# A change to a kernel

A Trainium2 kernel in Tile. Each change is traced through the code before it is run; then its result is given, and at the end why.

## The inputs

The reference program's inputs, by name, type and shape:

~~~text
x: float32 [2, 1024, 256]
ctx_1024: float32 [2, 77, 256]
fside_1x16xSxS2_0: float32 [1, 16, 1024, 77]
mask_Bx1x1xS2_ff0: float32 [2, 1, 1, 77]
L0_attn_Wq: float32 [256, 256]
L0_attn_Wk: float32 [256, 256]
L0_attn_Wv: float32 [256, 256]
L0_attn_Wff: float32 [256, 256]
L0_attn_bff: float32 [256]
L0_xattn_Wq: float32 [256, 1024]
L0_xattn_Wk: float32 [256, 1024]
L0_xattn_Wv: float32 [256, 1024]
L0_xattn_Wo: float32 [1024, 256]
L0_xattn_bo: float32 [256]
L0_ffn_ln_g: float32 [256]
L0_ffn_ln_b: float32 [256]
L0_ffn_attn_w: float32 [256, 256]
L0_ffn_attn_b: float32 [256]
L0_ffn_gate_w: float32 [256, 8]
L0_ffn_w1: float32 [8, 256, 1024]
L0_ffn_b1: float32 [8, 1024]
L0_ffn_w2: float32 [8, 1024, 256]
L0_ffn_b2: float32 [8, 256]
L0_ffn_next_w: float32 [256, 256]
L0_ffn_next_b: float32 [256]
L1_attn_adj_rows: int32 [32768]
L1_attn_adj_cols: int32 [32768]
L1_attn_adj_vals: float32 [32768]
L1_attn_wq: float32 [256, 64]
L1_attn_wk: float32 [256, 64]
L1_attn_wv_w: float32 [256, 256]
L1_attn_wv_b: float32 [256]
L1_attn_qkv_w: float32 [256, 1536]
L1_attn_out_w: float32 [512, 256]
L1_attn_out_b: float32 [256]
L1_attn_conv_w: float32 [8, 1, 33, 1]
L1_xattn_Wq: float32 [256, 1024]
L1_xattn_Wk: float32 [256, 1024]
L1_xattn_Wv: float32 [256, 1024]
L1_xattn_Wo: float32 [1024, 256]
L1_ffn_Wg: float32 [8, 256, 256]
L1_ffn_Wu: float32 [8, 256, 256]
L1_ffn_Wd: float32 [8, 256, 256]
L1_ffn_Wr: float32 [256, 8]
L1_ffn_temperature: float32 [1]
~~~

## The kernel

This version passes the check below. Parts that the changes do not touch are left out, as marked.

~~~python
import math
from contextlib import ExitStack
import concourse.bass as bass
import concourse.tile as tile
from concourse import bass_isa, mybir
from concourse._compat import with_exitstack
from concourse.masks import make_identity
F32 = mybir.dt.float32
F32R = mybir.dt.float32r
BF16 = mybir.dt.bfloat16
I32 = mybir.dt.int32
AF = mybir.ActivationFunctionType
ALU = mybir.AluOpType
AX = mybir.AxisListType
P = 128
B = 2
S = 1024
D = 256
NB = S // P
NT = B * NB
KV = 77
EPS = 1e-5
@with_exitstack
def decoder(ctx: ExitStack, tc: tile.TileContext, a: dict, out: bass.AP):
    nc = tc.nc
    V, SC, G, PE = nc.vector, nc.scalar, nc.gpsimd, nc.tensor
    const = ctx.enter_context(tc.tile_pool(name="const", bufs=1))
    small = ctx.enter_context(tc.tile_pool(name="small", bufs=2))
    xp = ctx.enter_context(tc.tile_pool(name="x", bufs=1))
    dram = ctx.enter_context(tc.tile_pool(name="scratch", bufs=1, space=bass.MemoryType.DRAM))
    pool = {}
    def open_pools(st, w=5, xt=4):
# ... lines 33 to 38 stand in the diff
        return pool["ps"].tile([P, 1024], F32, tag="big", name=name, bufs=3)
    def acc(name):
        return pool["ps"].tile([P, 512], F32, tag="acc", name=name, bufs=2)
# ... lines 42 to 47 stand in the diff
        t = pool["w"].tile([P, 2048], F32, tag="w", name=name)
        t = t[:, : c * n].rearrange("p (c n) -> p c n", c=c)
        nc.sync.dma_start(t, src.rearrange("(c p) n -> p c n", p=P))
        return t
    def load(name, src, pool=None, dtype=F32):
        t = (pool or const).tile(list(src.shape), dtype, tag=name, name=name, bufs=1)
        nc.sync.dma_start(t, src)
        return t
    def load_rows(name, src, pool=None):
        t = (pool or const).tile([P, src.shape[1]], F32, tag=name, name=name, bufs=1)
        nc.sync.dma_start(t, src.to_broadcast([P, src.shape[1]]))
        return t
    turn = [0]
    def evac(dst, src, scale=None, eng=None):
        if eng is None:
            turn[0] ^= 1
            eng = "s" if turn[0] else "v"
        if eng == "s":
            if scale is None:
                SC.copy(dst, src)
            else:
                SC.activation(dst, src, AF.Copy, scale=scale)
        elif scale is None:
            V.tensor_copy(dst, src)
        else:
            V.tensor_scalar_mul(dst, src, scale)
    def mm(o, lhsT, rhs, first=True, last=True):
        PE.matmul(o, lhsT=lhsT, rhs=rhs, start=first, stop=last)
    def mm3(o, l, r, first=True, last=True):
        mm(o, l[0], r[0], first, False)
        mm(o, l[0], r[1], False, False)
        mm(o, l[1], r[0], False, last)
    def cut(t, *idx):
        return t[0][idx], t[1][idx]
    def parts(pool, shape, tag, bufs=None):
        return tuple(
            pool.tile(shape, F32R, tag=tag + e, name=tag + e, bufs=bufs) for e in ("_hi", "_lo")
        )
    def bc(t, shape):
        return t.unsqueeze(2).to_broadcast(shape)
    ident = const.tile([P, P], F32, name="ident")
# ... lines 89 to 91 left out
    for t in range(NT):
        xt = xall[:, t, :]
        (nc.sync if t % 2 == 0 else nc.gpsimd).dma_start(xt, a["x"][t * P : (t + 1) * P, :])
        x.append(xt)
    def transposed(tiles, tag, pool, post=None):
        r = pool.tile([P, 2, S], F32, tag=tag, name=tag)
        for n in range(2):
            p = big("tr")
            p3 = p.rearrange("p (c n) -> p c n", c=2)
# ... lines 101 to 110 left out
    def transposed2(tiles, dst):
        for n in range(4):
            p = acc("tr")
            p3 = p.rearrange("p (c n) -> p c n", c=2)
# ... lines 115 to 122 left out
    def turn_tiles(tiles, dst):
        p = misc("tr")
        p3 = p.rearrange("p (c n) -> p c n", c=2)
        for i in range(2):
            for c in range(2):
                PE.transpose(p3[:, c, i * P : (i + 1) * P], tiles[i][:, c * P : (c + 1) * P], ident)
        split_psum(dst, p3)
    def split(dst, src):
        V.tensor_copy(dst[0], src)
        G.tensor_tensor(dst[1], src, dst[0], op=ALU.subtract)
    def split_psum(dst, src, scale=1.0):
        if scale == 1.0:
            SC.copy(dst[0], src)
            V.tensor_tensor(dst[1], src, dst[0], op=ALU.subtract)
        else:
            SC.activation(dst[0], src, AF.Copy, scale=scale)
            V.scalar_tensor_tensor(
                dst[1], src, scale, dst[0].bitcast(F32), op0=ALU.mult, op1=ALU.subtract
            )
    def x_transposed():
        return [transposed(x[b * NB : (b + 1) * NB], "xT", pool["xT"]) for b in range(B)]
# ... lines 144 to 148 left out
            st = small.tile([P, 6], F32, tag="st", name="st", bufs=4)
# ... lines 150 to 161 left out
    def add_rows(row):
        for t in range(NT):
            G.tensor_tensor(x[t], x[t], row, op=ALU.add)
# ... lines 165 to 176 left out
    def project_heads(name, w, cols, xT, pool, scale=None, bufs=2, add=None):
# ... lines 178 to 188 left out
        V.tensor_reduce(minus_max, s, axis=AX.X, op=ALU.max, negate=True)
# ... lines 190 to 201 left out
                pt = pool.tile([P, 2, 512], F32, tag="pt", name="pt", bufs=3)
                SC.activation(pt.rearrange("p i n -> p (i n)"), st, AF.Exp)
                flush()
                def values(o=o, pt=pt, s=s, ch=ch):
                    for i in range(2):
                        j = 2 * s + i
                        mm(o[: v(j).shape[1], :], v(j), pt[:, i, :], j == 0, j == NB - 1)
                    if s == NB // 2 - 1:
                        finish(o, ch)
# ... lines 211 to 213 left out
        after = None
# ... lines 215 to 234 left out
        for qt in range(NB):
            PE.transpose(p[:, qt * P : (qt + 1) * P], nm[:, qt, :], ident)
        return p
    def self_attention():
        HD = 16
        with ExitStack() as st:
# ... lines 241 to 252 left out
            zero = pp.tile([2, S], F32, name="zero", bufs=1)
# ... lines 254 to 330 left out
                nm = pp.tile([P, 32], F32, tag="nm", name="nm")
# ... lines 332 to 344 left out
            def values(b, g, i):
                q, k, v = qs[i], ks[i], vs[b]
                before = None
                acc_ = None
                def product(ch, kt, es):
# ... lines 350 to 354 left out
                    if kt == NB - 1:
# ... lines 356 to 360 left out
                        p4 = p.rearrange("p (t s e) -> p t s e", t=4, s=4)
# ... lines 362 to 371 left out
                for ch in range(2):
                    for kt in range(NB):
                        es = []
# ... lines 375 to 383 left out
                        before = (ch, kt, es)
                product(*before)
            def finish(b):
                oT = parts(pp, [P, 2, S], "xT", 1)
# ... lines 388 to 417 left out
            for i, (b, g) in enumerate(groups):
                if i == 0:
                    for _ in side:
                        pass
                    add_rows(bff)
                    stacks(1, *groups[1])
                nxt = maxima((i + 1) % 2) if i + 1 < len(groups) else iter(())
                for n, _ in enumerate(values(b, g, i % 2)):
# ... lines 426 to 428 left out
                        next(side, None)
                for _ in nxt:
                    pass
                if i + 2 < len(groups):
                    stacks(i % 2, *groups[i + 2])
                if i == 3:
# ... lines 435 to 504 stand in the diff
                V.tensor_tensor(
                    dst4, src, bias[:, hs, :].rearrange("p (k h) j -> p k h j", k=2), op=ALU.add
                )
# ... lines 508 to 594 stand in the diff
                cols = slice(u * 256, (u + 1) * 256)
                raw = pp.tile([P, 4, 2, 256], F32, tag="raw", name="raw", bufs=1)
                for k, n in enumerate(("Wq", "Wk", "Wv")):
                    nc.sync.dma_start(
                        raw[:, k, :, :], a["L0_xattn_" + n][:, cols].rearrange("(c p) n -> p c n", p=P)
                    )
                nc.sync.dma_start(raw[:, 3, :, :], a["L0_xattn_Wo"][cols, :].rearrange("(c p) n -> p c n", p=P))
                wt = parts(pp, [P, 3, 2, 256], "wt", 1)
                wo = parts(pp, [P, 2, 256], "wo", 2)
                for k in range(3):
                    split(cut(wt, slice(None), k), raw[:, k, :, :])
                split(wo, raw[:, 3, :, :])
                yield
                v = pp.tile([P, NB, 256], F32, tag="v", name="v")
                for j in range(4):
                    p = misc("v")
                    for i in range(2):
                        for c in range(2):
                            mm3(
# ... lines 614 to 659 left out
            scale = 0.125
            ready = {}
            def prepare():
                for b in range(B):
# ... lines 664 to 666 left out
                    for u in range(4):
# ... lines 668 to 670 left out
                        wt, wo, v = r
# ... lines 672 to 684 left out
            def scores(i):
                b, r, ch, qt, h = units[i]
                qa, ka, kl, wo, v = need((b, r))
                if (b, r, ch) not in chunks:
                    chunks[b, r, ch] = (
                        small.tile([P, 2, 2], F32, tag="z", name="z", bufs=4),
                        pp.tile([P, 2, NB, QW], F32, tag="pT", name="pT"),
                    )
                z, pT = chunks[b, r, ch]
                qs = slice(ch * QW + qt * P, ch * QW + (qt + 1) * P)
                mine = slice(h * 64, h * 64 + 64)
                s = pool["ps"].tile([P, S], F32, tag="s", name="s", bufs=2)
                for n in range(2):
                    ns = slice(n * 512, (n + 1) * 512)
                    mm(s[:, ns], qa[h][:, qs], ka[h][:, ns], True, False)
                for n in range(2):
                    ns = slice(n * 512, (n + 1) * 512)
                    mm(s[:, ns], qa[h][mine, qs], kl[mine, ns], False, True)
                nm = small.tile([P, 1], F32, tag="nm", name="nm", bufs=4)
                V.tensor_reduce(nm, s, axis=AX.X, op=ALU.max, negate=True)
                e = pp.tile([P, S], F32, tag="e", name="e", bufs=3)
                SC.activation(e, s, AF.Exp, bias=nm, accum_out=z[:, qt, h : h + 1])
                return e
# ... lines 708 to 711 left out
                    t = pool["ps"].tile([P, 4, P], F32, tag="t", name="t", bufs=2)
# ... lines 713 to 723 left out
                o = pool["ps"].tile([P, 512], F32, tag="o", name="o", bufs=1)
# ... lines 725 to 740 left out
                of = pp.tile([P, QW], F32, tag="of", name="of")
# ... lines 742 to 777 left out
    def positional_experts():
        E, FC = 8, 8
        with ExitStack() as st:
# ... lines 781 to 792 left out
            xT = x_transposed()
            xa = p3.tile([P, 2, B, S], F32, tag="xa", name="xa", bufs=1)
# ... lines 795 to 829 left out
            def hidden(e):
# ... lines 831 to 833 left out
                for g in range(2):
                    p = big("h")
                    p4 = p.rearrange("p (f b n) -> p f b n", f=4, b=B)
                    for i in range(4):
# ... lines 838 to 846 left out
                        SC.activation(
# ... lines 848 to 850 left out
                            bias=b1[:, e * FC + f : e * FC + f + 1],
                        )
                return e, h, w2
            def result(e, h, w2):
                y = p3.tile([P, 2, B, P], F32, tag="y", name="y")
                p = acc("y")
                p4 = p.rearrange("p (d b n) -> p d b n", d=2, b=B)
# ... lines 858 to 866 left out
                for dc in range(2):
                    V.tensor_scalar_add(
                        y[:, dc, :, :], p4[:, dc, :, :], b2[:, e * 2 + dc : e * 2 + dc + 1]
                    )
                for b in range(B):
                    t = b * NB + e
                    q = acc("nx")
                    for c in range(2):
                        mm(q[:, :D], y[:, c, b, :], nw[:, c, :], c == 0, c == 1)
                    g = p3.tile([P, D], F32, tag="g", name="g", bufs=3)
                    V.tensor_tensor(g, q[:, :D], nb, op=ALU.add)
                    SC.activation(g, g, AF.Gelu)
                    V.tensor_tensor(x[t], x[t], g, op=ALU.add)
            before = None
            for e in range(E):
                now = hidden(e)
                if before is not None:
                    result(*before)
# ... lines 885 to 923 stand in the diff
                band = load("band", a["L1_attn_band"], pn)
                xm = pn.tile([P, 2, B, LM], F32, name="xm", bufs=1)
                for b in range(B):
                    V.tensor_reduce(
                        xm[:, :, b, :],
                        xT[b].rearrange("p c (m l) -> p c m l", l=S // LM),
                        axis=AX.X,
                        op=ALU.add,
                    )
                qbd = []
                for b in range(B):
                    q = pn.tile([P, NP, P], F32, tag=f"qbd{b}", name=f"qbd{b}", bufs=1)
                    G.memset(q, 0.0)
                    qbd.append(q)
                kbd = pn.tile([P, NP, P], F32, name="kbd", bufs=1)
                G.memset(kbd, 0.0)
                kl = pn.tile([P, NP, B, LM], F32, name="kl", bufs=1)
                pq, pk = acc("ql"), acc("kl")
# ... lines 942 to 970 left out
                p3 = p.rearrange("p (g m) -> p g m", m=LM)
# ... lines 972 to 974 left out
                s8 = small.tile([P, 16], F32, tag="sm", name="s8")
# ... lines 976 to 1064 left out
                    t = small.tile([P, 16], F32, tag="sm", name="t1")
# ... lines 1066 to 1076 left out
                def landmarks_on_tokens(pr, k):
# ... lines 1078 to 1080 left out
                    nm = small.tile([P, 1], F32, tag="nm", name="nm3", bufs=4)
                    tot = small.tile([P, 4], F32, tag="tot", name="tot3", bufs=3)
# ... lines 1083 to 1101 left out
                for pr in range(NP):
                    cols = slice(pr * P, (pr + 1) * P)
# ... lines 1104 to 1114 left out
                for pr in range(NP):
# ... lines 1116 to 1120 left out
                    parts = []
# ... lines 1122 to 1143 left out
            pb = st.enter_context(tc.tile_pool(name="enc", bufs=2))
# ... lines 1145 to 1151 left out
            for i in range(NB):
                p = acc("xg")
                for pr in range(NP):
                    mm(p[:, :D], outT[:, pr, i * P : (i + 1) * P], wo[:, pr, :], pr == 0, pr == NP - 1)
                V.tensor_tensor(enc[:, 1, i, :], p[:, :D], ob, op=ALU.add)
                V.tensor_tensor(enc[:, 0, i, :], enc[:, 1, i, :], x[i], op=ALU.add)
                G.tensor_tensor(enc[:, 1, i, :], enc[:, 1, i, :], x[NB + i], op=ALU.add)
            encT = transposed([enc[:, 0, i, :] for i in range(NB)], "xT", pool["xT"])
            p = big("qk")
# ... lines 1161 to 1164 left out
                        wqk[:, c, :],
                        encT[:, c, n * 512 : (n + 1) * 512],
                        c == 0,
                        c == 1,
                    )
            qd = pb.tile([64, S], F32, name="qd", bufs=1)
# ... lines 1171 to 1184 stand in the diff
                    p = acc("val")
# ... lines 1186 to 1231 stand in the diff
            SC.activation(al, al, AF.Exp, bias=r2)
            V.tensor_reduce(r3, al, axis=AX.X, op=ALU.add)
            G.partition_all_reduce(r4, r3, P, bass_isa.ReduceOp.add)
            V.reciprocal(r4, r4)
            V.tensor_scalar_mul(al, al, r4)
            V.tensor_scalar_mul(nal, al, -1.0)
            for b in range(B):
                for i in range(NB):
                    t = b * NB + i
                    w = pb.tile([P, D], F32, tag="wei", name="wei")
                    y = pb.tile([P, D], F32, tag="y", name="y")
                    SC.activation(w, val[:, b, i, :], AF.Sigmoid, scale=nal[:, i : i + 1])
                    SC.activation(w, w, AF.Square)
                    V.scalar_tensor_tensor(
                        y, val[:, b, i, :], al[:, i : i + 1], enc[:, b, i, :], op0=ALU.mult, op1=ALU.subtract
                    )
                    V.tensor_tensor(y, y, w, op=ALU.mult)
# ... lines 1249 to 1291 stand in the diff
        E = 8
        C = 1.0 / math.e
        LO = 0.5 - math.log(4.0 / 3.0)
        HI = 0.5
        with ExitStack() as st:
            open_pools(st)
            p6 = st.enter_context(tc.tile_pool(name="re", bufs=2))
            wr = p6.tile([P, 2, E], F32, name="wr", bufs=1)
            nc.sync.dma_start(wr, a["L1_ffn_Wr"].rearrange("(c p) n -> p c n", p=P))
            tmp = load_rows("tmp", a["L1_ffn_temperature"], p6)
            xT = [parts(p6, [P, 2, S], f"xT{b}", bufs=1) for b in range(B)]
            for b in range(B):
                transposed2(x[b * NB : (b + 1) * NB], xT[b])
            wr2 = parts(p6, [P, 2, E], "wr2", bufs=1)
            V.tensor_copy(wr2[0], wr)
            V.tensor_tensor(wr2[1], wr, wr2[0], op=ALU.subtract)
            def e3(name):
                return p6.tile([P, NT, E], F32, name=name, tag=name, bufs=1)
            def e2(name):
# ... lines 1311 to 1338 left out
            G.iota(
                down_, pattern=[[-1, E]], base=E, channel_multiplier=0, allow_small_or_imprecise_dtypes=True
# ... lines 1341 to 1397 left out
            def back(e, wt, n, h2):
                for i in range(4):
                    t = n * 4 + i
                    p = bank("eo")
                    for ic in range(2):
                        mm3(
                            p[:, :D],
                            cut(h2, slice(None), ic, slice(i * P, (i + 1) * P)),
                            cut(wt, slice(None), 2, ic),
# ... lines 1407 to 1409 left out
                    V.scalar_tensor_tensor(
                        x[t], p[:, :D], w[:, t, e : e + 1], x[t], op0=ALU.mult, op1=ALU.add
# ... lines 1412 to 1414 left out
            before = None
            for e in range(E):
                wt = weights(e)
                for n in range(4):
                    now = front(e, wt, n)
                    if before is not None:
                        back(*before)
# ... lines 1422 to 1431 stand in the diff
def _layout(i):
    import numpy as np
    def by_partition(v):
        return v.reshape(-1, P).T
    conv = i["L1_attn_conv_w"].reshape(8, 33)
    band = np.zeros((P, 8, 160), conv.dtype)
    for p in range(P):
        band[p, :, p : p + 33] = conv[:, ::-1]
    r = {
        "x": i["x"].reshape(B * S, D),
# ... lines 1442 to 1447 stand in the diff
        "L0_attn_WffT": i["L0_attn_Wff"].T,
        "L0_attn_bff": i["L0_attn_bff"].reshape(1, D),
        "L0_xattn_bo": i["L0_xattn_bo"].reshape(1, D),
        "L0_xattn_bo2": by_partition(i["L0_xattn_bo"]),
        "L0_ffn_ln_g": by_partition(i["L0_ffn_ln_g"]),
        "L0_ffn_ln_b": by_partition(i["L0_ffn_ln_b"]),
# ... lines 1454 to 1456 left out
        "L0_ffn_next_b": i["L0_ffn_next_b"].reshape(1, D),
        "L1_attn_adj_rows": i["L1_attn_adj_rows"].reshape(P, 256),
        "L1_attn_adj_cols": i["L1_attn_adj_cols"].reshape(P, 256),
        "L1_attn_adj_vals": i["L1_attn_adj_vals"].reshape(P, 256),
        "L1_attn_wqk": np.concatenate([i["L1_attn_wq"], i["L1_attn_wk"]], axis=1),
        "L1_attn_wv_b": i["L1_attn_wv_b"].reshape(1, D),
        "L1_attn_out_b": i["L1_attn_out_b"].reshape(1, D),
        "L1_attn_band": band,
        "L1_ffn_temperature": i["L1_ffn_temperature"].reshape(1, 1),
# ... lines 1466 to 1472 stand in the diff
    return {k: np.ascontiguousarray(v) for k, v in r.items()}
def kernel(**inputs):
    import concourse.bacc as _bacc
    import numpy as _np
    from concourse.bass_utils import run_bass_kernel_spmd as _run
    arrays = _layout({k: _np.asarray(v) for k, v in inputs.items()})
    nc = _bacc.Bacc("TRN2", target_bir_lowering=False, num_devices=1)
# ... lines 1480 to 1483 left out
    out = nc.dram_tensor("out_x", (B * S, D), F32, kind="ExternalOutput").ap()
# ... lines 1485 to 1487 left out
    return r.results[0]["out_x"].reshape(B, S, D)
~~~

## The check

Each version is built for the chip and then run in the instruction-level simulator with its race detector on. The run must end, and the outputs must be finite and agree with the reference within bounds. A version can fail by a data race, a semaphore race, a deadlock, NaN or inf, wrong values, a read of memory that it has not written, or a refusal by the build. The simulator fills memory that was never written with NaN and refuses most reads of bytes that still belong to an earlier tile. Tile gives a tile its slot at its first write; tiles of one tag take their slots in the order in which the code first writes them, while other ready work may be reordered; a deadlock over slots is found when the kernel is built.

## Change 1, to the kernel above

~~~diff
--- before.py
+++ after.py
@@ -33,6 +33,7 @@
         pool["ps"] = st.enter_context(tc.tile_pool(name="ps", bufs=2, space=bass.MemoryType.PSUM))
         if w:
             pool["w"] = st.enter_context(tc.tile_pool(name="w", bufs=w))
+        pool["legacy"] = xt > 0
         if xt:
             pool["xT"] = st.enter_context(tc.tile_pool(name="xT", bufs=xt))
     def big(name):
@@ -42,6 +43,8 @@
     def bank(name):
         return pool["ps"].tile([P, 512], F32, tag="big", name=name, bufs=3)
     def misc(name):
+        if pool["legacy"]:
+            return acc(name)
         return pool["ps"].tile([P, 512], F32, tag="misc", name=name, bufs=1)
     def wtile(name, src):
         c, n = src.shape[0] // P, src.shape[1]
@@ -435,70 +438,107 @@
                     side = finish(0)
             for _ in finish(1):
                 pass
-    def context_kv(wk, wv, ctxT, pool):
-        kbd, v77 = [], []
-        for b in range(B):
-            k = pool.tile([P, 8, 2, KV], F32, tag=f"kbd{b}", name=f"kbd{b}", bufs=1)
-            G.memset(k, 0.0)
-            kbd.append(k)
+    C = 16 * KV
+    NC = -(-C // P)
+    def context_weights(pp, nm, scale):
+        gd = [[dram.tile([P, 2, C], F32, name=f"{nm}g{b}{i}") for i in range(2)] for b in range(B)]
+        ud = [[dram.tile([C, D], F32, name=f"{nm}u{b}{i}") for i in range(2)] for b in range(B)]
+        ctxT = pp.tile([P, 2, B * KV], F32, tag="ctxT", name="ctxT", bufs=1)
+        nc.sync.dma_start(ctxT, a["ctxT"].rearrange("(c p) n -> p c n", p=P))
         for pr in range(8):
-            p = acc("kc")
-            for c in range(2):
-                mm(p[:, : B * KV], wk[:, c, pr * P : (pr + 1) * P], ctxT[:, c, :], c == 0, c == 1)
-            for b in range(B):
-                for h in range(2):
-                    rows = slice(h * 64, h * 64 + 64)
-                    evac(kbd[b][rows, pr, h, :], p[rows, b * KV : (b + 1) * KV])
-        for b in range(B):
-            p = big("vc")
-            for n in range(2):
+            cols = slice(pr * P, (pr + 1) * P)
+            w = pp.tile([P, 4, 256], F32, tag="cw", name="cw")
+            nc.sync.dma_start(w[:, 0, :], a[nm + "_WqT"][cols, :])
+            for i, n in ((1, "_Wk"), (2, "_Wv")):
+                nc.sync.dma_start(
+                    w[:, i, :].rearrange("p (c n) -> p c n", c=2),
+                    a[nm + n][:, cols].rearrange("(c p) n -> p c n", p=P),
+                )
+            nc.sync.dma_start(w[:, 3, :], a[nm + "_Wo"][cols, :])
+            p = misc("ck")
+            for i in range(2):
                 for c in range(2):
                     mm(
-                        p[:KV, n * 512 : (n + 1) * 512],
-                        ctxT[:, c, b * KV : (b + 1) * KV],
-                        wv[:, c, n * 512 : (n + 1) * 512],
+                        p[:, i * 256 : i * 256 + B * KV],
+                        w[:, 1 + i, c * P : (c + 1) * P],
+                        ctxT[:, c, :],
                         c == 0,
                         c == 1,
                     )
-            vv = pool.tile([KV, 8, 2, P], F32, tag=f"v77{b}", name=f"v77{b}", bufs=1)
-            G.memset(vv, 0.0)
-            p4 = p[:KV, :].rearrange("p (r h e) -> p r h e", r=8, h=2)
+            kv = pp.tile([P, 2, B * KV], F32, tag="ckv", name="ckv")
+            SC.copy(kv, p.rearrange("p (i n) -> p i n", i=2)[:, :, : B * KV])
+            yield
+            g = pp.tile([P, 2, B, 2, KV], F32, tag="cg", name="cg", bufs=1)
             for h in range(2):
-                evac(vv[:, :, h, h * 64 : h * 64 + 64], p4[:, :, h, :])
-            v77.append(vv)
-        return kbd, v77
-    def context_q(wq, xTb, n, pool, scale=None):
-        q = pool.tile([P, 8, 512], F32, tag="qc", name="qc")
-        for g in range(4):
-            p = big("qc")
-            for i in range(2):
-                pr = g * 2 + i
+                r = slice(h * 64, h * 64 + 64)
+                p = misc("cg")
                 for c in range(2):
-                    mm(
-                        p[:, i * 512 : (i + 1) * 512],
-                        wq[:, c, pr * P : (pr + 1) * P],
-                        xTb[:, c, n * 512 : (n + 1) * 512],
-                        c == 0,
-                        c == 1,
-                    )
-            evac(q[:, g * 2 : g * 2 + 2, :].rearrange("p i n -> p (i n)"), p, scale)
-        return q
-    def context_scores(q, qt, kbd, pool, bias=None):
-        pr_ = pool.tile([P, 16, KV], F32, tag="pc", name="pc")
+                    mm(p[:, c * 256 : c * 256 + B * KV], w[r, 0, c * P : (c + 1) * P], kv[r, 0, :])
+                SC.activation(
+                    g[:, :, :, h, :],
+                    p.rearrange("p (c n) -> p c n", c=2)[:, :, : B * KV].rearrange("p c (b n) -> p c b n", b=B),
+                    AF.Copy,
+                    scale=scale,
+                )
+                yield
+            gh = parts(pp, [P, 2, B, 2, KV], "cgp", 1)
+            SC.copy(gh[0], g)
+            G.tensor_tensor(gh[1], g, gh[0], op=ALU.subtract)
+            for b in range(B):
+                for i in range(2):
+                    nc.sync.dma_start(
+                        gd[b][i][:, :, pr * 2 * KV : (pr + 1) * 2 * KV],
+                        gh[i].bitcast(F32)[:, :, b, :, :].rearrange("p c h n -> p c (h n)"),
+                    )
+            u = pp.tile([KV, B, 2, D], F32, tag="cu", name="cu", bufs=1)
+            for h in range(2):
+                r = slice(h * 64, h * 64 + 64)
+                p = misc("cu")
+                for b in range(B):
+                    mm(p[:KV, b * D : (b + 1) * D], kv[r, 1, b * KV : (b + 1) * KV], w[r, 3, :])
+                SC.copy(u[:, :, h, :], p[:KV, :].rearrange("p (b n) -> p b n", b=B))
+                yield
+            uh = parts(pp, [KV, B, 2, D], "cup", 1)
+            SC.copy(uh[0], u)
+            G.tensor_tensor(uh[1], u, uh[0], op=ALU.subtract)
+            for b in range(B):
+                for i in range(2):
+                    nc.sync.dma_start(
+                        ud[b][i][pr * 2 * KV : (pr + 1) * 2 * KV, :].rearrange("(h j) n -> j h n", h=2),
+                        uh[i].bitcast(F32)[:, b, :, :],
+                    )
+            yield
+        yield gd, ud
+    def context_load(pp, saved, b):
+        g = parts(pp, [P, 2, C], f"g{b}", 1)
+        u = parts(pp, [P, NC, D], f"u{b}", 1)
+        for i in range(2):
+            nc.sync.dma_start(g[i].bitcast(F32), saved[0][b][i])
+            n = C // P
+            nc.sync.dma_start(
+                u[i].bitcast(F32)[:, :n, :], saved[1][b][i][: n * P, :].rearrange("(c p) n -> p c n", p=P)
+            )
+            nc.sync.dma_start(u[i].bitcast(F32)[: C - n * P, n, :], saved[1][b][i][n * P :, :])
+        return g, u
+    def context_scores(pp, xT, i, g, bias=None):
+        e = pp.tile([P, 16, KV], F32, tag="ce", name="ce", bufs=3)
         mx = small.tile([P, 16], F32, tag="mx", name="mx")
         for half in range(2):
-            s = big("sc")
-            s2 = s.rearrange("p (k n) -> p k n", k=2)
-            for i in range(4):
-                mm(
-                    s2[:, i // 2, (i % 2) * 2 * KV : (i % 2 + 1) * 2 * KV],
-                    q[:, half * 4 + i, qt * P : (qt + 1) * P],
-                    kbd[:, half * 4 + i, :, :].rearrange("p h j -> p (h j)"),
-                )
+            s = pool["ps"].tile([P, 2, 512], F32, tag="s", name="s", bufs=2)
+            for c in range(2):
+                for k in range(3):
+                    for q in range(2):
+                        o = (half * 2 + q) * 4 * KV
+                        mm(
+                            s[:, q, : 4 * KV],
+                            xT[k // 2][:, c, i * P : (i + 1) * P],
+                            g[k % 2][:, c, o : o + 4 * KV],
+                            c == 0 and k == 0,
+                            c == 1 and k == 2,
+                        )
             hs = slice(half * 8, half * 8 + 8)
-            dst = pr_[:, hs, :]
-            src = s2[:, :, : 4 * KV].rearrange("p k (h j) -> p k h j", h=4)
-            dst4 = dst.rearrange("p (k h) j -> p k h j", k=2)
+            src = s[:, :, : 4 * KV].rearrange("p k (h j) -> p k h j", h=4)
+            dst4 = e[:, hs, :].rearrange("p (k h) j -> p k h j", k=2)
             m = mx[:, hs]
             m4 = m.rearrange("p (k h) -> p k h", k=2).unsqueeze(3).to_broadcast([P, 2, 4, KV])
             if bias is not None:
@@ -508,87 +548,79 @@
                 src = dst4
             V.tensor_reduce(m, src, axis=AX.X, op=ALU.max)
             V.tensor_tensor(dst4, src, m4, op=ALU.subtract)
-        SC.activation(pr_, pr_, AF.Exp)
+        SC.activation(e, e, AF.Exp)
         sm = small.tile([P, 16], F32, tag="sm", name="sm")
-        V.tensor_reduce(sm, pr_, axis=AX.X, op=ALU.add)
+        V.tensor_reduce(sm, e, axis=AX.X, op=ALU.add)
         V.reciprocal(sm, sm)
-        G.tensor_tensor(pr_, pr_, bc(sm, [P, 16, KV]), op=ALU.mult)
-        return pr_
-    def context_values(pr_, v77, dst, pool):
-        for half in range(2):
-            t = big("pcT")
-            for i in range(8):
-                PE.transpose(t[:KV, i * P : (i + 1) * P], pr_[:, half * 8 + i, :], ident)
-            pt = pool.tile([KV, 8, P], F32, tag="pct", name="pct")
-            for h, eng in ((0, "v"), (1, "s")):
-                evac(
-                    pt[:, h * 4 : (h + 1) * 4, :].rearrange("p j n -> p (j n)"),
-                    t[:KV, h * 512 : (h + 1) * 512],
-                    eng=eng,
-                )
-            o = acc("oc")
-            for i in range(8):
-                pr, h = half * 4 + i // 2, i % 2
-                mm(o[:, (i // 2) * P : (i // 2 + 1) * P], v77[:, pr, h, :], pt[:, i, :], h == 0, h == 1)
-            evac(dst[:, half * 4 : half * 4 + 4, :], o.rearrange("p (i n) -> p i n", i=4), eng="s")
-    def cross_attention():
-        scale = 0.125
-        o1T = []
+        G.tensor_tensor(e, e, bc(sm, [P, 16, KV]), op=ALU.mult)
+        return e
+    def context_values(pp, e, u):
+        ef = e.rearrange("p h j -> p (h j)")
+        eT = parts(pp, [P, NC, P], "ceT")
+        for n in range(0, NC, 4):
+            t = pool["ps"].tile([P, 4, P], F32, tag="t", name="t", bufs=2)
+            m = min(4, NC - n)
+            full = sum((n + j + 1) * P <= C for j in range(m))
+            for j in range(m):
+                w = min(P, C - (n + j) * P)
+                PE.transpose(t[:w, j, :], ef[:, (n + j) * P : (n + j) * P + w], ident)
+            split_psum(cut(eT, slice(None), slice(n, n + full)), t[:, :full, :])
+            if full < m:
+                w = C % P
+                split_psum(cut(eT, slice(0, w), n + full), t[:w, full, :])
+        o = pool["ps"].tile([P, 512], F32, tag="o", name="o", bufs=1)
+        for c in range(NC):
+            w = min(P, C - c * P)
+            mm3(o[:, :D], cut(eT, slice(0, w), c), cut(u, slice(0, w), c), c == 0, c == NC - 1)
+        return o[:, :D]
+    def first_attention(saved):
+        out = []
         with ExitStack() as st:
-            open_pools(st)
-            xT = x_transposed()
-            wq = wtile("xwq", a["L0_xattn_Wq"])
-            wk = wtile("xwk", a["L0_xattn_Wk"])
-            wv = wtile("xwv", a["L0_xattn_Wv"])
-            wo = wtile("xwo", a["L0_xattn_Wo"])
-            pc = st.enter_context(tc.tile_pool(name="xa", bufs=2))
-            bo = load("bo", a["L0_xattn_bo2"], pc)
-            ctxT = pc.tile([P, 2, B * KV], F32, tag="ctxT", name="ctxT", bufs=1)
-            nc.sync.dma_start(ctxT, a["ctxT"].rearrange("(c p) n -> p c n", p=P))
-            kbd, v77 = context_kv(wk, wv, ctxT, pc)
+            open_pools(st, 0, 0)
+            pp = st.enter_context(tc.tile_pool(name="xa", bufs=2))
+            bor = load_rows("bor", a["L0_xattn_bo"], pp)
+            if saved is None:
+                for saved in context_weights(pp, "L0_xattn", 0.125):
+                    pass
             for b in range(B):
-                r = pool["xT"].tile([P, 2, S], F32, tag="xT", name="o1T")
-                o1T.append(r)
-                for n in range(2):
-                    q = context_q(wq, xT[b], n, pc, scale)
-                    oT = pc.tile([P, 8, 512], F32, tag="ocT", name="ocT", bufs=1)
-                    before = None
-                    for qt in range(5):
-                        pr_ = context_scores(q, qt, kbd[b], pc) if qt < 4 else None
-                        if before is not None:
-                            context_values(before, v77[b], oT[:, :, (qt - 1) * P : qt * P], pc)
-                        before = pr_
-                    for dc in range(2):
-                        p = acc("o1")
-                        for i in range(8):
-                            mm(p, wo[:, i, dc * P : (dc + 1) * P], oT[:, i, :], i == 0, i == 7)
-                        V.scalar_tensor_tensor(
-                            r[:, dc, n * 512 : (n + 1) * 512],
-                            p,
-                            bo[:, dc : dc + 1],
-                            xT[b][:, dc, n * 512 : (n + 1) * 512],
-                            op0=ALU.add,
-                            op1=ALU.add,
-                        )
-            saved = []
-            for b in range(B):
-                saved.append([])
-                for k, src in enumerate((o1T[b], xT[b])):
-                    t = parts(pc, [P, 2, S], "sp", 1)
-                    V.tensor_copy(t[0], src)
-                    V.tensor_tensor(t[1], src, t[0], op=ALU.subtract)
+                g, u = context_load(pp, saved, b)
+                xT = parts(pp, [P, 2, S], "xT", 1)
+                oT = parts(pp, [P, 2, S], "oT", 1)
+                for n in range(4):
+                    turn_tiles(
+                        x[b * NB + 2 * n : b * NB + 2 * n + 2],
+                        cut(xT, slice(None), slice(None), slice(n * 256, n * 256 + 256)),
+                    )
+                before = None
+                o1 = None
+                for i in range(NB + 1):
+                    now = context_scores(pp, xT, i, g) if i < NB else None
+                    if i < NB:
+                        G.tensor_tensor(x[b * NB + i], x[b * NB + i], bor, op=ALU.add)
+                    if before is not None:
+                        p = context_values(pp, before, u)
+                        j = i - 1
+                        if j % 2 == 0:
+                            o1 = pp.tile([P, 2, D], F32, tag="o1", name="o1")
+                        V.tensor_tensor(o1[:, j % 2, :], p, x[b * NB + j], op=ALU.add)
+                        if j % 2 == 1:
+                            turn_tiles(
+                                [o1[:, 0, :], o1[:, 1, :]],
+                                cut(oT, slice(None), slice(None), slice((j - 1) * P, (j + 1) * P)),
+                            )
+                    before = now
+                out.append([])
+                for k, t in enumerate((oT, xT)):
                     for i in range(2):
                         d = dram.tile([P, 2, S], F32, name=f"save{b}{k}{i}")
                         nc.sync.dma_start(d, t[i].bitcast(F32))
-                        saved[b].append(d)
-        return saved
+                        out[b].append(d)
+        return out
     def second_attention(saved):
         QW = 256
         with ExitStack() as st:
             open_pools(st, 0, 0)
             pp = st.enter_context(tc.tile_pool(name="xb", bufs=2))
-            bor = load_rows("bor", a["L0_xattn_bo"], pp)
-            add_rows(bor)
             o2 = parts(pp, [P, 2, S], "o2", 1)
             x2 = parts(pp, [P, 2, S], "x2", 1)
             def quarter(u, b):
@@ -885,39 +917,100 @@
                 before = now
             result(*before)
             norm(range(NT))
+    NE = 256
+    def edge_matrix(pp, matrix):
+        er = pp.tile([P, NE], I32, name="er", bufs=1)
+        ec = pp.tile([P, NE], I32, name="ec", bufs=1)
+        ev = pp.tile([P, NE], F32, name="ev", bufs=1)
+        for t, n in ((er, "rows"), (ec, "cols"), (ev, "vals")):
+            nc.sync.dma_start(t, a["L1_attn_adj_" + n])
+        zero = pp.tile([P, S], F32, name="ez", bufs=1)
+        V.memset(zero, 0.0)
+        for i in range(NB):
+            nc.sync.dma_start(matrix[i * P * S : (i + 1) * P * S, :].rearrange("(p n) o -> p (n o)", p=P), zero)
+        nc.sync.dma_start(matrix[S * S :, :], zero[:, 0:1])
+        yield
+        key = pp.tile([P, NE], F32, name="ekey", bufs=1)
+        t0 = pp.tile([P, NE], F32, name="et0", bufs=1)
+        t1 = pp.tile([P, NE], F32, name="et1", bufs=1)
+        spare = pp.tile([P, 1], F32, name="espare", bufs=1)
+        G.iota(spare, pattern=[[0, 1]], base=S * S, channel_multiplier=1, allow_small_or_imprecise_dtypes=True)
+        V.tensor_scalar(t0, ec, 0.0, float(S), op0=ALU.is_lt, op1=ALU.mult)
+        V.tensor_tensor(t0, t0, ec, op=ALU.add)
+        V.tensor_scalar(t0, t0, 0.0, S - 1.0, op0=ALU.max, op1=ALU.min)
+        V.tensor_scalar(t1, er, 0.0, S - 1.0, op0=ALU.max, op1=ALU.min)
+        V.scalar_tensor_tensor(key, t1, float(S), t0, op0=ALU.mult, op1=ALU.add)
+        V.tensor_tensor(t1, t1, er, op=ALU.is_equal)
+        V.tensor_scalar(key, key, spare, None, op0=ALU.subtract)
+        V.tensor_tensor(t1, key, t1, op=ALU.mult)
+        V.tensor_scalar(key, t1, spare, None, op0=ALU.add)
+        yield
+        rows = dram.tile([NE, P], F32, name="erows")
+        p = misc("ek")
+        for i in range(2):
+            PE.transpose(p[:, i * P : (i + 1) * P], key[:, i * P : (i + 1) * P], ident)
+        kT = pp.tile([P, 2, P], F32, name="ekT", bufs=1)
+        SC.copy(kT, p[:, : 2 * P].rearrange("p (i n) -> p i n", i=2))
+        nc.sync.dma_start(rows.rearrange("(i p) n -> p i n", p=P), kT)
+        v4 = pp.tile([P, NE, 4], BF16, name="ev4", bufs=1)
+        r = t0
+        V.tensor_copy(v4[:, :, 0], ev)
+        V.tensor_tensor(r, ev, v4[:, :, 0], op=ALU.subtract)
+        V.tensor_copy(v4[:, :, 1], r)
+        V.tensor_tensor(v4[:, :, 2], r, v4[:, :, 1], op=ALU.subtract)
+        e2 = pp.tile([P, 4], F32, name="e2", bufs=1)
+        i2 = pp.tile([P, 2], I32, name="ei2", bufs=1)
+        G.iota(i2[:, 0:1], pattern=[[0, 1]], base=(63 + 127) << 23, channel_multiplier=-(1 << 23))
+        G.iota(i2[:, 1:2], pattern=[[0, 1]], base=(127 - 63) << 23, channel_multiplier=1 << 23)
+        V.tensor_copy(e2[:, 0:2], i2.bitcast(F32))
+        V.tensor_copy(v4[:, :, 3], e2[:, 0:1].to_broadcast([P, NE]))
+        yield
+        BLK = 16
+        for k in range(NE // BLK):
+            cs = slice(k * BLK, (k + 1) * BLK)
+            kb = pp.tile([P, BLK, P], F32, tag="ekb", name="ekb", bufs=1)
+            nc.sync.dma_start(
+                kb.rearrange("p c n -> p (c n)"),
+                rows[cs, :].rearrange("(o c) n -> o (c n)", o=1).to_broadcast([P, BLK * P]),
+            )
+            same = pp.tile([P, BLK, P], BF16, tag="esame", name="esame", bufs=1)
+            V.tensor_tensor(same, kb, bc(key[:, cs], [P, BLK, P]), op=ALU.is_equal)
+            yield
+            p = misc("es")
+            for c in range(BLK):
+                mm(p[:, c * 4 : c * 4 + 4], same[:, c, :], v4[:, k * BLK + c, :])
+            p3 = p[:, : BLK * 4].rearrange("p (c f) -> p c f", f=4)
+            tot = pp.tile([P, BLK], F32, tag="etot", name="etot")
+            w = pp.tile([P, BLK], F32, tag="ew", name="ew")
+            idx = pp.tile([P, BLK], I32, tag="eidx", name="eidx")
+            V.tensor_reduce(tot, p3[:, :, 0:3], axis=AX.X, op=ALU.add)
+            V.tensor_scalar(w, p3[:, :, 3], e2[:, 1:2], 2.5, op0=ALU.mult, op1=ALU.is_le)
+            V.tensor_tensor(w, w, t1[:, cs], op=ALU.mult)
+            V.tensor_scalar(idx, w, spare, None, op0=ALU.add)
+            for c in range(BLK):
+                G.indirect_dma_start(
+                    out=matrix,
+                    out_offset=bass.IndirectOffsetOnAxis(ap=idx[:, c : c + 1], axis=0),
+                    in_=tot[:, c : c + 1],
+                    in_offset=None,
+                    compute_op=ALU.add,
+                )
+                yield
     def landmark_attention():
-        NP, LM, NE = 4, 64, 256
+        NP, LM = 4, 64
         with ExitStack() as st:
             open_pools(st)
             pe = st.enter_context(tc.tile_pool(name="edges", bufs=1))
-            dram = st.enter_context(tc.tile_pool(name="dram", bufs=1, space=bass.MemoryType.DRAM))
             xT = x_transposed()
             wq = wtile("nwq", a["L1_attn_qkv_w"][:, 0:512])
             wk = wtile("nwk", a["L1_attn_qkv_w"][:, 512:1024])
             wv = wtile("nwv", a["L1_attn_qkv_w"][:, 1024:1536])
             wo = wtile("nwo", a["L1_attn_out_w"])
-            er = load("er", a["L1_attn_adj_rows"], pe, I32)
-            ec = load("ec", a["L1_attn_adj_cols"], pe, I32)
-            ev = load("ev", a["L1_attn_adj_vals"], pe)
-            idx = pe.tile([P, NE], I32, name="idx")
-            lo = pe.tile([P, NE], F32, name="lo")
-            hi = pe.tile([P, NE], F32, name="hi")
-            t0 = pe.tile([P, NE], F32, name="t0")
-            t1 = pe.tile([P, NE], F32, name="t1")
-            ti = pe.tile([P, NE], I32, name="ti")
-            iota = pe.tile([P, P], F32, name="iota")
-            G.iota(
-                iota, pattern=[[1, P]], base=0, channel_multiplier=0, allow_small_or_imprecise_dtypes=True
-            )
-            V.tensor_scalar(t0, ec, 0.0, float(S), op0=ALU.is_lt, op1=ALU.mult)
-            V.tensor_tensor(t0, t0, ec, op=ALU.add)
-            V.tensor_scalar(t0, t0, 0.0, S - 1.0, op0=ALU.max, op1=ALU.min)
-            V.tensor_scalar(t1, er, 0.0, S - 1.0, op0=ALU.max, op1=ALU.min)
-            V.scalar_tensor_tensor(idx, t1, float(S), t0, op0=ALU.mult, op1=ALU.add)
-            V.tensor_single_scalar(ti, er, 7, op=ALU.arith_shift_right)
-            V.tensor_copy(hi, ti)
-            V.tensor_single_scalar(ti, er, P - 1, op=ALU.bitwise_and)
-            V.tensor_copy(lo, ti)
+            matrix = dram.tile([S * S + P, 1], F32, name="matrix")
+            with ExitStack() as se:
+                pee = se.enter_context(tc.tile_pool(name="em", bufs=2))
+                for _ in edge_matrix(pee, matrix):
+                    pass
             outT = pe.tile([P, NP, S], F32, name="outT")
             with ExitStack() as s2:
                 pn = s2.enter_context(tc.tile_pool(name="ny", bufs=2))
@@ -1171,14 +1264,18 @@
             kd = pb.tile([64, S], F32, name="kd", bufs=1)
             SC.copy(qd, p[0:64, :])
             V.tensor_copy(kd, p[64:128, :])
-            data = dram.tile([S, S], F32, name="data")
+            al = pb.tile([P, NB], F32, name="al", bufs=1)
             for i in range(NB):
+                em = pb.tile([P, S], F32, tag="em", name="em")
+                nc.sync.dma_start(
+                    em, matrix[i * P * S : (i + 1) * P * S, :].rearrange("(p n) o -> p (n o)", p=P)
+                )
                 p = big("data")
                 for n in range(2):
                     mm(p[:, n * 512 : (n + 1) * 512], qd[:, i * P : (i + 1) * P], kd[:, n * 512 : (n + 1) * 512])
-                d = pb.tile([P, S], F32, tag="d", name="d")
-                evac(d, p, 0.125)
-                nc.sync.dma_start(data[i * P : (i + 1) * P, :], d)
+                V.scalar_tensor_tensor(
+                    em, p, 0.125, em, op0=ALU.mult, op1=ALU.mult, accum_out=al[:, i : i + 1]
+                )
             val = pb.tile([P, B, NB, D], F32, name="val", bufs=1)
             for b in range(B):
                 for i in range(NB):
@@ -1186,46 +1283,11 @@
                     for c in range(2):
                         mm(p[:, :D], xT[b][:, c, i * P : (i + 1) * P], wvw[:, c, :], c == 0, c == 1)
                     V.tensor_tensor(val[:, b, i, :], p[:, :D], vb, op=ALU.add)
-            flat = data.rearrange("r (c o) -> (r c) o", o=1)
-            gat = pe.tile([P, NE], F32, name="gat")
-            ar = acc("ar")
-            BLK = 16
-            for blk in range(NE // BLK):
-                cs = slice(blk * BLK, (blk + 1) * BLK)
-                for c in range(blk * BLK, (blk + 1) * BLK):
-                    G.indirect_dma_start(
-                        out=gat[:, c : c + 1],
-                        out_offset=None,
-                        in_=flat,
-                        in_offset=bass.IndirectOffsetOnAxis(ap=idx[:, c : c + 1], axis=0),
-                    )
-                con = small.tile([P, BLK], F32, tag="con", name="con")
-                V.tensor_tensor(con, gat[:, cs], ev[:, cs], op=ALU.mult)
-                ohl = pb.tile([P, BLK, P], F32, tag="ohl", name="ohl")
-                V.tensor_tensor(
-                    ohl,
-                    iota.unsqueeze(1).to_broadcast([P, BLK, P]),
-                    bc(lo[:, cs], [P, BLK, P]),
-                    op=ALU.is_equal,
-                )
-                ohh = pb.tile([P, BLK, NB], F32, tag="ohh", name="ohh")
-                V.tensor_tensor(
-                    ohh,
-                    iota[:, :NB].unsqueeze(1).to_broadcast([P, BLK, NB]),
-                    bc(hi[:, cs], [P, BLK, NB]),
-                    op=ALU.is_equal,
-                )
-                V.tensor_tensor(ohh, ohh, bc(con, [P, BLK, NB]), op=ALU.mult)
-                for i in range(BLK):
-                    c = blk * BLK + i
-                    mm(ar[:, :NB], ohl[:, i, :], ohh[:, i, :], c == 0, c == NE - 1)
-            al = pb.tile([P, NB], F32, name="al", bufs=1)
             nal = pb.tile([P, NB], F32, name="nal", bufs=1)
             r1 = pb.tile([P, 1], F32, name="r1", bufs=1)
             r2 = pb.tile([P, 1], F32, name="r2", bufs=1)
             r3 = pb.tile([P, 1], F32, name="r3", bufs=1)
             r4 = pb.tile([P, 1], F32, name="r4", bufs=1)
-            V.tensor_copy(al, ar[:, :NB])
             V.tensor_reduce(r1, al, axis=AX.X, op=ALU.max)
             G.partition_all_reduce(r2, r1, P, bass_isa.ReduceOp.max)
             V.tensor_scalar_mul(r2, r2, -1.0)
@@ -1249,43 +1311,37 @@
                     G.tensor_tensor(y, y, enc[:, b, i, :], op=ALU.add)
                     V.scalar_tensor_tensor(x[t], y, 2.0, x[t], op0=ALU.mult, op1=ALU.add)
             norm(range(NT))
-    def biased_cross_attention():
+    def biased_cross_attention(saved):
         with ExitStack() as st:
-            open_pools(st)
-            wq = wtile("ywq", a["L1_xattn_Wq"])
-            wk = wtile("ywk", a["L1_xattn_Wk"])
-            wv = wtile("ywv", a["L1_xattn_Wv"])
-            wo = wtile("ywo", a["L1_xattn_Wo"])
-            pc = st.enter_context(tc.tile_pool(name="ya", bufs=2))
-            ctxT = pc.tile([P, 2, B * KV], F32, tag="ctxT", name="ctxT", bufs=1)
-            nc.sync.dma_start(ctxT, a["ctxT"].rearrange("(c p) n -> p c n", p=P))
-            mask = [load_rows(f"mask{b}", a["mask"][b : b + 1, :], pc) for b in range(B)]
-            xT = x_transposed()
-            kbd, v77 = context_kv(wk, wv, ctxT, pc)
-            def scores(n, qt, b, q, bias):
-                bm = pc.tile([P, 16, KV], F32, tag="bm", name="bm", bufs=1)
-                G.tensor_tensor(bm, bias, mask[b].unsqueeze(1).to_broadcast([P, 16, KV]), op=ALU.add)
-                return n * 4 + qt, b, context_scores(q[b], qt, kbd[b], pc, bm)
-            def values(i, b, pr_):
+            open_pools(st, 0, 0)
+            pp = st.enter_context(tc.tile_pool(name="ya", bufs=2))
+            if saved is None:
+                for saved in context_weights(pp, "L1_xattn", 1.0):
+                    pass
+            mask = [load_rows(f"mask{b}", a["mask"][b : b + 1, :], pp) for b in range(B)]
+            gu, xT = [], []
+            for b in range(B):
+                gu.append(context_load(pp, saved, b))
+                xT.append(parts(pp, [P, 2, S], f"xT{b}", 1))
+                for n in range(4):
+                    turn_tiles(
+                        x[b * NB + 2 * n : b * NB + 2 * n + 2],
+                        cut(xT[b], slice(None), slice(None), slice(n * 256, n * 256 + 256)),
+                    )
+            before = None
+            def values(i, b, e):
                 t = b * NB + i
-                oT = pc.tile([P, 8, P], F32, tag="ocT", name="ocT")
-                context_values(pr_, v77[b], oT, pc)
-                p = acc("yo")
-                for j in range(8):
-                    mm(p[:, :D], oT[:, j, :], wo[:, j, :], j == 0, j == 7)
-                V.tensor_tensor(x[t], x[t], p[:, :D], op=ALU.add)
-            before = None
-            for n in range(2):
-                q = [context_q(wq, xT[b], n, pc) for b in range(B)]
-                for qt in range(4):
-                    bias = pc.tile([P, 16, KV], F32, tag="bias", name="bias")
-                    i = n * 4 + qt
-                    nc.sync.dma_start(bias.rearrange("p h j -> p (h j)"), a["fside"][i * P : (i + 1) * P, :])
-                    for b in range(B):
-                        now = scores(n, qt, b, q, bias)
-                        if before is not None:
-                            values(*before)
-                        before = now
+                V.tensor_tensor(x[t], x[t], context_values(pp, e, gu[b][1]), op=ALU.add)
+            for i in range(NB):
+                bias = pp.tile([P, 16, KV], F32, tag="bias", name="bias", bufs=1)
+                nc.sync.dma_start(bias.rearrange("p h j -> p (h j)"), a["fside"][i * P : (i + 1) * P, :])
+                for b in range(B):
+                    bm = pp.tile([P, 16, KV], F32, tag="bm", name="bm", bufs=1)
+                    G.tensor_tensor(bm, bias, mask[b].unsqueeze(1).to_broadcast([P, 16, KV]), op=ALU.add)
+                    now = i, b, context_scores(pp, xT[b], i, gu[b][0], bm)
+                    if before is not None:
+                        values(*before)
+                    before = now
             values(*before)
             norm(range(NT))
     def routed_experts():
@@ -1422,10 +1478,10 @@
                     before = now
             back(*before)
     self_attention()
-    second_attention(cross_attention())
+    second_attention(first_attention(None))
     positional_experts()
     landmark_attention()
-    biased_cross_attention()
+    biased_cross_attention(None)
     routed_experts()
     for t in range(NT):
         nc.sync.dma_start(out[t * P : (t + 1) * P, :], x[t])
@@ -1442,6 +1498,8 @@
         "ctxT": i["ctx_1024"].transpose(2, 0, 1).reshape(D, B * KV),
         "fside": i["fside_1x16xSxS2_0"][0].transpose(1, 0, 2).reshape(S, 16 * KV),
         "mask": i["mask_Bx1x1xS2_ff0"].reshape(B, KV),
+        "L0_xattn_WqT": i["L0_xattn_Wq"].T,
+        "L1_xattn_WqT": i["L1_xattn_Wq"].T,
         "L0_attn_WqT": i["L0_attn_Wq"].T,
         "L0_attn_WkT": i["L0_attn_Wk"].T,
         "L0_attn_WvT": i["L0_attn_Wv"].T,
@@ -1466,7 +1524,7 @@
     }
     for k in (
         "L0_xattn_Wq L0_xattn_Wk L0_xattn_Wv L0_xattn_Wo L0_ffn_attn_w L0_ffn_w1 L0_ffn_w2 L0_ffn_next_w "
-        "L1_attn_wv_w L1_attn_qkv_w L1_attn_out_w L1_xattn_Wq L1_xattn_Wk L1_xattn_Wv L1_xattn_Wo "
+        "L1_attn_wv_w L1_attn_qkv_w L1_attn_out_w L1_xattn_Wk L1_xattn_Wv L1_xattn_Wo "
         "L1_ffn_Wg L1_ffn_Wu L1_ffn_Wd L1_ffn_Wr"
     ).split():
         r[k] = i[k]
~~~

### Trace

1. Hunks in order.
- `open_pools`, `misc`: flag `legacy = xt > 0`; `misc` then returns an `acc` tile.
- `context_weights`, `context_load`: DRAM `gd`, `ud`; SBUF tags `cw`, `ckv`, `cg`, `cgp`, `cu`, `cup`, `g{b}`, `u{b}`; PSUM `misc`. C = 1232, NC = 10.
- `context_scores`, `context_values`: PSUM tags `s`, `t`, `o`; SBUF `ce`, `ceT`.
- `first_attention`: pool `xa`; the `bor` add moves here from `second_attention`.
- `edge_matrix`: DRAM `matrix`, pool `em`, scatter with add. `landmark_attention` reads `matrix` into `em`, `al` via `accum_out`.
- `biased_cross_attention`: pool `ya`. `_layout`: two `WqT` arrays.

2. PSUM banks in both context stages: `misc` 1, `s` [P,2,512] x 2 = 4, `t` 2, `o` 1. Total 8 of 8. In `landmark_attention`, `open_pools(st)` has xt = 4, so `misc` is `acc`: `big` 6 + `acc` 2 = 8.

3. SBUF, bytes per partition. Shared weight tags: `ctxT` 1232, `cw` 8192, `ckv` 2464, `cg` 2464, `cgp` 4928, `cu` 4096, `cup` 8192 = 31568. `g0`, `g1` 4 x 9856 = 39424; `u0`, `u1` 4 x 10240 = 40960; `ce` 3 x 4928 = 14784; `ceT` 2 x 2 x 5120 = 20480. Sum 147216. Pool `ya` adds `xT0`, `xT1` 32768, `bias` and `bm` 9856, masks 616: 190456. With `xall` 16384 and `ident` 512: 207352. The Trainium skill, "SBUF — State Buffer", gives about 208 KiB = 212992 usable. That leaves about 5,500 for `small` and padding. Printed `small` tags: `mx` 128, `sm` 128, `st` 96, `z` 64, `nm` 16, `tot` 48, under 600. It fits narrowly. Pool `xa` adds 32768 + `o1` 4096 + `bor` 1024 = 185104, which is 5352 below `ya`.

4. Row tiles in one bank? Each h in the `cg` and `cu` loops takes its own `p = misc(...)`; with `bufs=1` the h = 1 matmuls wait for the ScalarE read of the h = 0 tile. `w[r, 0, ...]` and `kv[r, 0, :]` both start at partition 0 or 64. In `misc("ck")` group i = 0 (columns 0..153) closes before group i = 1 (256..409) starts, so the cleared bits touch no open sum. In `s`, q selects the bank, one group of six matmuls each.

5. Score products. `xT[k // 2]` with `g[k % 2]`: k = 0 hi·hi, k = 1 hi·lo, k = 2 lo·hi. Offsets o = 0, 308, 616, 924, ending at 1232. `gd` column `pr*154 + h*77 + j` is head 2pr+h, matching `e` [16, 77]; `ud` rows use `(h j)` at the same offset.

6. `context_values`. n = 0, 4: four full chunks. n = 8: m = 2, full = 1, w = 1232 − 1152 = 80; `split_psum` covers chunk 8 and `t[:80, 1, :]`. `mm3` at c = 9 reads `slice(0, 80)` of `eT` and `u`; `context_load` writes `[: C - n * P, n, :]`, exactly those 80 rows.

7. The moved `bor` add. `turn_tiles` reads `x` before `G.tensor_tensor(x, x, bor)`, so `xT` is without bias, as before. `o1 = p + x[j]` at trip j+1 reads after the add at trip j: attention + bias + x, the old `r`. `x` ends with `bor` added once. `xT`, `oT` have one slot; the b = 0 saves release them before b = 1 writes.

8. Keys. `t1` first holds the clamped row, then the validity flag, then `V.tensor_tensor(t1, key, t1, op=ALU.mult)` = (key − spare)·valid. `key = t1 + spare`. Values stay under 2^20 + 128, exact in fp32. An invalid edge gets `spare` = S·S + p, unique per partition and inside `matrix`, whose tail of 128 rows is zeroed by `matrix[S * S :, :]`.

9. Duplicates within one scatter. The Trainium skill, "DMA: Bandwidth & Descriptors", requires unique indices in one indirect scatter. `same[p, c, n]` compares key[n, c] with key[p, c]; the matmul gives the group sum of the three bf16 parts of `ev` and of `2^(63−p)`. The patterns: 190<<23 = 1593835520 fits int32; p = 127 gives exponent field 63; the second runs from field 64 to 191. The iota values are small multiples of 2^23, exact. Then w = Σ 2^(p−q) over the group. The smallest member gets under 2 (at most 2 after rounding); any other gets at least 1 + 2 = 3. `is_le 2.5` keeps one. The largest product is about 2^64·2^64 only with members 0, 1, ... and p = 127; a pair (0, 127) gives 2^127, finite. Losers get w = 0, `idx = spare`, unique rows. Winners get t1 + spare = key. Indices are unique per DMA.

10. Are the 256 accumulating DMAs ordered with each other? Different columns can share a key, and spare rows are hit often. The same page warns that overlapping accumulates lose additions unless the later waits for the earlier. Every one names `out=matrix`, the whole tile from `dram.tile([S * S + P, 1], ...)`, so Tile records write-after-write between them, after the nine zeroing DMAs, and before the `em` loads. The order rests on that tile dependency; how the race detector treats a dynamic destination the Trainium skill does not say.

11. The 16 matmuls into `misc("es")` are each start and stop on disjoint four-column slices; bits are cleared, data stays. `v4` has all four lanes written. `e2[:, 2:4]` is unwritten and unread. `rows` is written whole through `kT`; row i·128+p is key column i·128+p. `acc` slots: `ek` and each `es` are read and released in turn; no other `acc` tile is live then.

12. New `al`. `em = 0.125·p·em` with `accum_out` sums over columns: Σ vals·data[row, col] per row i·128+p, the old `ar[lo, hi]`. Out-of-range rows matched no `hi` one-hot before and now land in spare rows. One PSUM tensor input only. Slot counts: `ce` has two live tiles of three; `bias`, `bm` are consumed inside `context_scores` before the next write.

13. Operand legality. DMAs into `g[i].bitcast(F32)` do not cast, so `nc.sync` is legal. GpSimd compute ops touch only SBUF. Whether the builder accepts float32r matmul operands filled by DMA through a bitcast depends on no printed check; the reload of the saved parts in `second_attention` is left out. The bf16 output `same` of `is_equal` is an exact 0 or 1. The removed inner `dram` leaves the outer pool in scope.

14. Weighing. No certain fault was found. Possible ones: SBUF space in `ya` at build (a few KB spare), a builder refusal of the scatter or `accum_out` form, and a race report on the scatters. The riskiest new access is the accumulating `G.indirect_dma_start`; `out=matrix` orders the DMAs and `op1=ALU.is_le` with 2.5 makes indices unique. The forecast is a pass.

Verdict before the run: it passes the check (chance of passing: 62 in 100).

### Result

The version passed the check.

## Why change 1 passed

A near version failed with a data race:

~~~text
PsumBankConflict: PSUM bank conflict (core 0): PE WRITE(cu_5348) and the earlier PE WRITE(cu_5348) both use PSUM bank 0, partitions 0-31, and nothing orders them: the earlier instruction is PE instruction #1969 and engine PE is only synchronized with PE instructions through #1968. PSUM collision: two Tensor Engine matmuls from different row tiles (stationary operands at SBUF partitions 0 and 64, tiling mode 64x128) write the same PSUM bank quadrant (partitions 0-76 and 0-76) without ordering. The PE array runs different row tiles of one tiling mode concurrently; on trn2 this is NRT error 1004 (PSUM_COLLISION) at 4 or more fp32 columns per matmul and silently wrong sums at 1-2 columns.
[cut]
~~~

From that version to this one:

~~~diff
--- before.py
+++ after.py
@@ -492,10 +492,10 @@
                     )
             u = pp.tile([KV, B, 2, D], F32, tag="cu", name="cu", bufs=1)
-            for b in range(B):
+            for h in range(2):
+                r = slice(h * 64, h * 64 + 64)
                 p = misc("cu")
-                for h in range(2):
-                    r = slice(h * 64, h * 64 + 64)
-                    mm(p[:KV, h * D : (h + 1) * D], kv[r, 1, b * KV : (b + 1) * KV], w[r, 3, :])
-                SC.copy(u[:, b, :, :], p[:KV, :].rearrange("p (h n) -> p h n", h=2))
+                for b in range(B):
+                    mm(p[:KV, b * D : (b + 1) * D], kv[r, 1, b * KV : (b + 1) * KV], w[r, 3, :])
+                SC.copy(u[:, :, h, :], p[:KV, :].rearrange("p (b n) -> p b n", b=B))
                 yield
             uh = parts(pp, [KV, B, 2, D], "cup", 1)
~~~

The near version broke in the new `cu` stage of `context_weights`. Its matmuls contract over 64 partitions, `r = slice(h * 64, h * 64 + 64)`, so h = 0 and h = 1 are different row tiles. The deciding rule comes from the Trainium skill, "PSUM — Partial Sum Buffer": different row tiles may not access one bank at the same time, and software must synchronise them. The message states the same rule.

The near version took one `p = misc("cu")` per b and looped h inside it. `kv[r, 1, ...]` at partitions 0 and 64 wrote `p[:KV, h * D : (h + 1) * D]`, disjoint columns of one bank. That matches the message: one tile `cu_5348`, stationary operands at partitions 0 and 64, output partitions 0-76 (KV = 77), and the earlier matmul, #1969, unordered with the later one, since PE is synchronized only through #1968.

In this version `for h in range(2):` is the outer loop and `p = misc("cu")` stands inside it. Both matmuls into a tile share one row tile. The tag has `bufs=1` here, so the h = 1 tile gets the bank only after `SC.copy(u[:, :, h, :], ...)` has read the h = 0 result. The `cg` loop is built the same way. Behaviour on a chip: not run.

The trace in hindsight. The forecast was right. Step 4 decided it: each h takes its own `misc` tile with one slot. Step 14 ranked the scatter as the riskiest access instead; the near run points at `cu`.

One detail of step 12 is false: only `bm` is read inside `context_scores`. The `bias` tile is read outside it, by `G.tensor_tensor(bm, bias, ...)`, once per b; both reads still come before the next `bias` write, so the conclusion stands.

Step 3 rested on left-out lines for `const` and `small`; step 13 on left-out reload code; step 10 assumed Tile orders the scatters through `out=matrix`. The result settles that `ya` fits, that the builder accepts the scatter, `accum_out` and bitcast forms, and that the race detector reports nothing on the scatters. It settles nothing about those scatters on a chip.

To carry over. When a change adds matmuls whose operands are partition slices starting at 0 and 64 in one tiling mode, check that the two slices never write the same PSUM bank quadrant without ordering, even at disjoint columns: one cure is to put the tile call inside the loop over the slice, as here.
